# A change to a kernel

A Trainium2 kernel in raw Bass. Each change is traced through the code before it is run; then its result is given, and at the end why.

## The inputs

From the reference program:

~~~python
kernel_name = 'mk_prb_d1_jaxref_r8_6d6c79'
~~~

The reference program's inputs, by name, type and shape:

~~~text
L0_attn_x: float32 [4, 1024, 128]
L0_attn_in_proj_w: float32 [256, 128]
L0_attn_in_proj_b: float32 [256]
L0_attn_conv_w: float32 [128, 1, 4]
L0_attn_conv_b: float32 [128]
L0_attn_x_proj_w: float32 [96, 128]
L0_attn_x_proj_b: float32 [96]
L0_attn_dt_proj_w: float32 [128, 64]
L0_attn_dt_proj_b: float32 [128]
L0_attn_A_log: float32 [1, 16]
L0_attn_D_param: float32 [128]
L0_attn_out_proj_w: float32 [128, 128]
L0_attn_out_proj_b: float32 [128]
L0_attn_skip_proj_w: float32 [128, 128]
L0_attn_skip_proj_b: float32 [128]
L0_ffn_rms_w: float32 [128]
L0_ffn_gate_w: float32 [8, 128]
L0_ffn_W1: float32 [8, 128, 512]
L0_ffn_b1: float32 [8, 512]
L0_ffn_W2: float32 [8, 512, 128]
L0_ffn_b2: float32 [8, 128]
~~~

## The kernel

This version passes the check below. Parts that the changes do not touch are left out, as marked.

~~~python
from contextlib import ExitStack
import concourse.bass as bass
from concourse import mybir
F32 = mybir.dt.float32
BF16 = mybir.dt.bfloat16
I32 = mybir.dt.int32
ALU = mybir.AluOpType
ACT = mybir.ActivationFunctionType
AX_X = mybir.AxisListType.X
P = 128
B, T, D = 4, 1024, 128
N = 16
K = 4
R = 64
E, F = 8, 512
L = 512
HALVES = T // L
CH = B * HALVES
BPC = L // P
NB = CH * BPC
EC = P // N
UNITS = D // EC
UB = UNITS * HALVES
QUADS = 4
FC = F // P
TILES = NB + E - 1
TPB = TILES // (B - 1)
# ... lines 28 to 33 stand in the diff
HEAD = 4
assert HEAD <= UNITS
DVE_P = {15, 31, 14, 30}
DVE_P_LAST = {15, 31, 14, 30, 5, 7, 9, 11, 13, 17, 19, 21, 23, 25, 27, 29}
# ... lines 38 to 59 left out
def block_program(nc, x, w_in, w_x, w_dt, w_out, w_skip, w_gate, w_exp, b1b2, cols, out_b2,
# ... lines 61 to 64 left out
    with ExitStack() as ctx:
        def sb(name, shape, dt=F32):
            return ctx.enter_context(nc.sbuf_tensor(name, shape, dt))
        def sem(name):
            return ctx.enter_context(nc.semaphore(name))
        acc = sb("acc", [P, NB, D])
        dd = sb("dd", [P, CH, 2, L])
        xc = sb("xc", [P, CH, L])
        sres = sb("sres", [P, CH, L])
        hst = sb("hst", [P, UNITS, L])
        xr = hst[:, UNITS // 2:UNITS, :].rearrange("p u (j d) -> p (u j) d", d=D)
        dbu = sb("dbu", [P, RING_B, L])
        ch_ = sb("ch", [P, RING_P, L])
        brep = sb("brep", [P, HALVES, L])
        crep = sb("crep", [P, HALVES, L])
        parts = sb("parts", [P, 3, 2 * L], BF16)
        rest = sb("rest", [P, 2 * L])
        stack = sb("stack", [P, HALVES, 4, 2, L], BF16)
        y1 = sb("y1", [P, L])
        yg = sb("yg", [P, L])
        wst = sb("wst", [P, 2, 2 * F])
        bst = sb("bst", [3, 2, F + D], BF16)
        xs = sb("xs", [P, 2, D])
        xsT = sb("xsT", [P, P])
        th = sb("th", [P, F])
        hid = sb("hid", [P, 2, F])
# ... lines 91 to 101 stand in the diff
        ones = sb("ones", [P, P])
        sel = sb("sel", [P, P], BF16)
        red = sb("red", [P, 4, 32])
        win = sb("win", [P, 2 * D])
        wx = sb("wx", [P, R + 2 * P])
        wdt = sb("wdt", [R, D])
        wout = sb("wout", [P, D])
        wskip = sb("wskip", [P, D])
        wgate = sb("wgate", [P, E])
# ... lines 111 to 116 stand in the diff
        bbp = crep[0:E, :, :].bitcast(BF16).rearrange("p h t -> p (h t)")[:, 0:3 * (F + D)].rearrange("p (k f) -> p k f", k=3)
        stats = sb("stats", [P, NB, 6])
        mv = sb("mv", [P, NB, 2])
        sm = sb("sm", [P, 12, NB])
        rt = hst[:, 2:5, :].rearrange("p u l -> p (u l)").rearrange("p (k e j) -> p k e j", k=6, e=E)
        first = sb("first", [P, E, NB])
# ... lines 123 to 129 stand in the diff
        score = sb("score", [P, NB])
        zero = th
        bank = [ctx.enter_context(nc.psum_tensor(f"bank{i}", [P, 512], F32)) for i in range(8)]
        bank_d, bank_u, bank_y, bank_h, bank_m, bank_f = bank[0:2], bank[2:4], bank[4], bank[5], bank[6], bank[7]
        rows_in = nc.dram_tensor("rows_in", [TILES * P, D], F32, kind="Internal").ap()
        rows_out = nc.dram_tensor("rows_out", [TILES * P, D], F32, kind="Internal").ap()
        bias_parts = nc.dram_tensor("bias_parts", [E, 3, F + D], BF16, kind="Internal").ap()
        part_rows = nc.dram_tensor("part_rows", [D, 3, 2, L], BF16, kind="Internal").ap()
# ... lines 138 to 143 stand in the diff
        tile_x_in = [sem(f"tile_x_in{i}") for i in range(2)]
        tile_w1_in = [sem(f"tile_w1_in{i}") for i in range(2)]
        tile_w2_in = [sem(f"tile_w2_in{i}") for i in range(2)]
# ... lines 147 to 151 left out
        const_made = sem("const_made")
        zero_made = sem("zero_made")
        sel_made = sem("sel_made")
        expa_made = sem("expa_made")
        nega_made = sem("nega_made")
        gatew_made = sem("gatew_made")
        aggregated = sem("aggregated")
# ... lines 159 to 166 stand in the diff
        xt_copied = sem("xt_copied")
        skip_made = sem("skip_made")
        gate_made = sem("gate_made")
        skip_added = sem("skip_added")
        inx_made = sem("inx_made")
        inres_made = sem("inres_made")
        xin_copied = sem("xin_copied")
        tap_made = sem("tap_made")
        conv_step = sem("conv_step")
        pad_made = sem("pad_made")
        xc_made = sem("xc_made")
        sres_made = sem("sres_made")
# ... lines 179 to 184 stand in the diff
        delta_made = sem("delta_made")
        du_made = sem("du_made")
        route = sem("route")
        rexp_made = sem("rexp_made")
        rank_made = sem("rank_made")
        routed = sem("routed")
        bsplit = sem("bsplit")
# ... lines 192 to 203 left out
        hi_made = sem("hi_made")
        rest_made = sem("rest_made")
        mid_made = sem("mid_made")
        lo_made = sem("lo_made")
# ... lines 208 to 213 left out
        hidden = sem("hidden")
        tanh_made = sem("tanh_made")
        gated = sem("gated")
# ... lines 217 to 224 stand in the diff
        BANKS, GROUPS, SLOTS = 2, 2, 2
        CREDITS = [(scanned, BANKS), (mulb, BANKS), (reduced, GROUPS), (down, SLOTS), (hidden, SLOTS), (xs_turned, SLOTS),
                   (gated, 1), (acc_added, 1),
                   (y1_made, 1), (ys_copied, 1), (pool_p, NP), (dve_p, ND), (ys_stored[0], 16), (ys_stored[1], 16)]
        def dd_of(c):
            if isinstance(c, int):
                return dd[:, c, :, :].rearrange("p w t -> p (w t)")
            return dd[:, bass.ds(c, 1), :, :].rearrange("p a w t -> p (a w t)")
# ... lines 233 to 236 left out
        def blocks_of(c):
            if isinstance(c, int):
                return acc[:, BPC * c:BPC * c + BPC, :]
            return acc[:, bass.ds(c * BPC, BPC), :]
        block = ctx.enter_context(nc.Block())
        @block.sync
        def _(sp):
            for credited, n in CREDITS:
                sp.sem_inc(credited, n)
# ... lines 246 to 254 stand in the diff
                    continue
                sp.dma_start(dst[tuple(slice(None) for _ in dst.shape)], src).then_inc(consts_in, 16)
            sp.wait_ge(zero_made, 1)
            sp.dma_start(rows_in[0:TILES // 3 * P, :].rearrange("(n p) d -> p n d", p=P),
                         zero[:, 0:P].unsqueeze(1).broadcast_to([P, TILES // 3, P])).then_inc(rows_zeroed, 16)
            sp.dma_start(rows_in[TILES // 3 * P:2 * TILES // 3 * P, :].rearrange("(n p) d -> p n d", p=P),
                         zero[:, 0:P].unsqueeze(1).broadcast_to([P, TILES // 3, P])).then_inc(rows_zeroed, 16)
            sp.dma_start(rows_in[2 * TILES // 3 * P:, :].rearrange("(n p) d -> p n d", p=P),
                         zero[:, 0:P].unsqueeze(1).broadcast_to([P, TILES // 3, P])).then_inc(rows_zeroed, 16)
            sp.wait_ge(bsplit, 6)
            sp.dma_start(bias_parts, bbp[:, :, :]).then_inc(bias_stored, 16)
            def store_parts(c):
                sp.wait_ge(lo_made, c + 1)
                if not (isinstance(c, int) and c == 0):
                    sp.wait_ge(repd, UNITS * (c - 1) + 1)
                    sp.wait_ge(repu, UNITS * (c - 1) + 1)
                sp.dma_start(part_rows.rearrange("d k w t -> d (k w t)"),
                             parts[:, :, :].rearrange("p k t -> p (k t)")).then_inc(parts_stored, 16)
            def load_stack(c, h):
                sp.wait_ge(parts_stored, 16 * (c + 1))
# ... lines 275 to 280 left out
            sp.wait_ge(bias_stored, 16)
            sp.wait_ge(scattered, 16 * NB)
            sp.wait_ge(routed, 2)
            weights, biases = {}, {}
            def load_rows(b, i):
                t, s = b * TPB + i, i % 2
                sp.wait_ge(xs_turned, t + (1 if i else 2))
                sp.dma_start(xs[:, s, :], rows_in[bass.ds(t * P, P), :]).then_inc(tile_x_in[s], 16)
            def load_w1(b, i):
# ... lines 290 to 293 left out
                sp.wait_ge(hidden, t + (1 if i else 2))
                sp.dma_start(wst[:, s, 0:F], weights[i][:, 0:F]).then_inc(tile_w1_in[s], 16)
                sp.dma_start(bst[:, s, 0:F], biases[i][:, 0:F]).then_inc(tile_w1_in[s], 16)
            def load_w2(b, i):
                t, s = b * TPB + i, i % 2
                sp.wait_ge(down, t + (1 if i else 2))
                sp.dma_start(wst[:, s, F:], weights[i][:, F:]).then_inc(tile_w2_in[s], 16)
                sp.dma_start(bst[:, s, F:], biases[i][:, F:]).then_inc(tile_w2_in[s], 16)
            def store_rows(b, i):
                t, s = b * TPB + i, i % 2
                sp.wait_ge(ys_copied, t + 1 + 1)
                sp.dma_start(rows_out[bass.ds(t * P, P), :], ysb[:, s, :]).then_inc(ys_stored[s], 16)
# ... lines 306 to 328 left out
            for c in range(CH):
                sp.wait_ge(combined, BPC * (c + 1))
                if c == CH - 1:
                    sp.wait_ge(acc_added, CH + 1)
                sp.dma_start(out_blocks[:, BPC * c:BPC * c + BPC, :], acc[:, BPC * c:BPC * c + BPC, :]).then_inc(out_stored, 16)
            sp.wait_ge(out_stored, 16 * CH)
        @block.gpsimd
        def _(pool):
# ... lines 337 to 348 stand in the diff
            for j in range(NB):
                pool.indirect_dma_start(out=rows_in[:, :], out_offset=bass.IndirectOffsetOnAxis(ap=posi[:, j:j + 1], axis=0),
                                        in_=xr[:, j, :], in_offset=None).then_inc(scattered, 16)
            def split_rest(c):
                pool.wait_ge(hi_made, c + 1)
                pool.tensor_tensor(rest[:, :], dd_of(c), parts[:, 0, :], ALU.subtract).then_inc(rest_made, 1)
# ... lines 355 to 363 stand in the diff
                more = not (last and h == HALVES - 1)
                if u == SLOT_REST and more:
                    split_rest(c + 1)
                if u == SLOT_LO and more:
                    split_lo(c + 1)
                if w in (pool_last if last else pool_units):
# ... lines 370 to 372 left out
                    pool.tensor_tensor(ch_[:, u % RING_P, :], hst[:, u, :], crep[:, h, :], ALU.mult).then_inc(pool_p, 1)
# ... lines 374 to 380 left out
                        pool.indirect_dma_start(out=gat[:, j % GAT, :], out_offset=None, in_=rows_out[:, :],
                                                in_offset=bass.IndirectOffsetOnAxis(ap=posi[:, j:j + 1], axis=0)
                                                ).then_inc(gathered[j % GAT], 16)
# ... lines 384 to 438 stand in the diff
            def split_mid(c):
                act.wait_ge(rest_made, c + 1)
                act.activation(parts[:, 1, :], rest[:, :], ACT.Copy).then_inc(mid_made, 1)
            def brep_copy(c, h):
                act.wait_ge(brep_mm, c + 1)
                if not (isinstance(c, int) and c == 0):
                    act.wait_ge(mulb, UNITS * (c - 1) + 1 + BANKS)
                act.activation(brep[:, h, :], bank_f[:, :], ACT.Identity, bias=col[:, 6:7]).then_inc(brep_ready, 1)
            def crep_copy(c, h):
                act.wait_ge(crep_mm, c + 1)
                if not (isinstance(c, int) and c == 0):
                    act.wait_ge(reduced, 4 * (c - 1) + GROUPS)
                act.activation(crep[:, h, :], bank_f[:, :], ACT.Identity, bias=col[:, 7:8]).then_inc(crep_ready, 1)
# ... lines 452 to 463 stand in the diff
                act.wait_ge(xs_turned, b * TPB + i + 1 + SLOTS)
                act.activation(xsT[:, :], bank_m[:, 0:P], ACT.Copy, scale=rms).then_inc(xs_copied, 1)
            def half_tanh(b, i):
# ... lines 467 to 469 left out
                act.activation(th[:, :], bank_h[:, :], ACT.Tanh, scale=0.5).then_inc(tanh_made, 1)
            def copy_rows(b, i):
# ... lines 472 to 474 left out
                act.activation(ysb[:, s, :], bank_m[:, P:2 * P], ACT.Copy).then_inc(ys_copied, 1)
            def slot(b, w, first_one, last):
# ... lines 477 to 498 left out
                if more and u == SLOT_B:
                    brep_copy(c + 1, hn)
# ... lines 501 to 504 left out
        def _(dve):
            steps = [0]
            def stat(ins):
                steps[0] += 1
# ... lines 509 to 562 stand in the diff
                    dve.tensor_copy(xin[1][:, 0:K - 1], xin[0][:, L:L + K - 1]).then_inc(pad_made, 1)
                    dve.wait_ge(pad_made, 2 + c // 2)
                dve.wait_ge(tap_made, c + 1)
                for n, k in enumerate(range(K - 2, -1, -1)):
                    if n:
# ... lines 568 to 579 stand in the diff
                done[0] += 1
                ins.then_inc(route, 1)
                dve.wait_ge(route, done[0])
            def per_token(v):
                return v.unsqueeze(1).broadcast_to([P, E, NB])
# ... lines 585 to 593 stand in the diff
            step(dve.tensor_scalar(score[:, :], score[:, :], 0.5, None, ALU.mult))
            step(dve.scalar_tensor_tensor(out=rt[:, 2], in0=rt[:, 0], scalar=0.0, in1=first[:, :, :],
                                          op0=ALU.is_equal, op1=ALU.mult))
            step(dve.tensor_reduce(sm[:, 10, :], by_token(rt[:, 2]), AX_X, ALU.max))
# ... lines 598 to 606 stand in the diff
            step(dve.tensor_scalar(cnti[:, :], cnti[:, :], 7, 7, ALU.logical_shift_right, ALU.logical_shift_left))
            step(dve.tensor_copy(cnt[:, 1, :], cnti[:, :]))
            step(dve.tensor_tensor_scan(cnt[:, 2, :], ones[:, 0:E], cnt[:, 1, :], 0.0, ALU.mult, ALU.add))
            step(dve.tensor_tensor(cnt[:, 3, :], cnt[:, 2, :], cnt[:, 1, :], ALU.subtract))
            step(dve.tensor_tensor(rt[:, 5], within, rt[:, 4], ALU.add))
            step(dve.tensor_tensor(rt[:, 5], rt[:, 5], total, ALU.subtract))
            step(dve.tensor_tensor(rt[:, 5], rt[:, 5], cnt[:, 3, :].unsqueeze(2).broadcast_to([P, E, NB]), ALU.add))
            step(dve.tensor_tensor(rt[:, 5], rt[:, 5], rt[:, 3], ALU.mult))
            step(dve.tensor_reduce(sm[:, 10, :], by_token(rt[:, 5]), AX_X, ALU.add))
            dve.tensor_copy(posi[:, :], sm[:, 10, :]).then_inc(routed, 1)
# ... lines 617 to 639 stand in the diff
                dve.wait_ge(brep_ready, b * HALVES + h + 1)
                dve.tensor_tensor(dbu[:, w % RING_B, :], bank_u[w % 2][:, :], brep[:, h, :], ALU.mult).then_inc(mulb, 1)
            def scan(b, w, last):
# ... lines 643 to 652 left out
                if w == UNITS // 2:
                    dve.wait_ge(scattered, 16 * NB)
                start = hst[:, u, L - 1:L] if h else 0.0
                dve.tensor_tensor_scan(hst[:, u, :], bank_d[w % 2][:, :], dbu[:, w % RING_B, :], start,
                                       ALU.mult, ALU.add).then_inc(scanned, 1)
            drive(0, 0)
            drive(0, 1)
            def combine(j):
                dve.wait_ge(gathered[j % GAT], 16 * (j // GAT + 1))
                dve.scalar_tensor_tensor(out=acc[:, j, :], in0=gat[:, j % GAT, :], scalar=score[:, j:j + 1],
                                         in1=acc[:, j, :], op0=ALU.mult, op1=ALU.add).then_inc(combined, 1)
            def add_skip(c):
                dve.wait_ge(reduced, 4 * (c + 1) + GROUPS)
                dve.scalar_tensor_tensor(out=y1[:, :], in0=row_of(xc, c), scalar=col[:, 4:5], in1=bank_y[:, :],
                                         op0=ALU.mult, op1=ALU.add).then_inc(y1_made, 1)
            def gate_sum(c):
                dve.wait_ge(y1_made, c + 1 + 1)
                dve.wait_ge(proj_made, c)
                dve.tensor_tensor(yg[:, :], y1[:, :], row_of(sres, c), ALU.mult).then_inc(yg_made, 1)
            def add_projection(c):
                dve.wait_ge(proj_made, c + 1)
                dve.tensor_tensor(blocks_of(c), blocks_of(c), bank_f[:, :].rearrange("p (j d) -> p j d", d=D),
                                  ALU.add).then_inc(acc_added, 1)
            def slot(b, w, first_one, last):
# ... lines 677 to 689 left out
                if w in (DVE_P_LAST if last else DVE_P):
# ... lines 691 to 693 left out
                    dve.tensor_tensor(ch_[:, u % RING_P, :], hst[:, u, :], crep[:, h, :], ALU.mult).then_inc(dve_p, 1)
                if not last:
                    for i in range(TPB):
                        if w == slot_gate(i):
# ... lines 698 to 700 left out
                            dve.scalar_tensor_tensor(out=hid[:, i % 2, :], in0=th[:, :], scalar=1.0, in1=bank_h[:, :],
                                                     op0=ALU.add, op1=ALU.mult).then_inc(gated, 1)
# ... lines 703 to 710 left out
            add_skip(CH - 1)
            gate_sum(CH - 1)
            dve.wait_ge(combined, NB)
            add_projection(CH - 1)
        @block.tensor
        def _(pe):
            def turn(c):
                pe.wait_ge(xn_made, BPC * (c + 1))
# ... lines 719 to 737 stand in the diff
                if c >= 1:
                    pe.wait_ge(sres_made, c)
                pe.matmul(bank[6][:, :], win[:, D:2 * D], xt, start=True, stop=True).then_inc(inres_made, 1)
# ... lines 741 to 771 stand in the diff
                    pe.wait_ge(low_copied, CH)
                else:
                    pe.wait_ge(acc_added, c - 1 + 1)
                pe.matmul(bank_f[:, :], wx[:, R:R + P], row_of(xc, c), start=True, stop=True).then_inc(brep_mm, 1)
            def crep_matmul(c):
                pe.wait_ge(brep_ready, c + 1)
                pe.matmul(bank_f[:, :], wx[:, R + P:R + 2 * P], row_of(xc, c), start=True, stop=True).then_inc(crep_mm, 1)
            def rep_u(b, w):
# ... lines 780 to 785 left out
                pe.matmul(bank_u[w % 2][:, :], sel[rows, :], stack[rows, h, m, 1, :], start=True, stop=True,
                          tile_position=(32 * q, 0)).then_inc(repu, 1)
            def rep_d(b, w):
                h, u = divmod(w, UNITS)
                m, q = divmod(u, QUADS)
                pe.wait_ge(scanned, b * UB + w - 1 + BANKS)
                rows = slice(32 * q, 32 * q + 3 * EC)
                pe.matmul(bank_d[w % 2][:, :], sel[rows, :], stack[rows, h, m, 0, :], start=True, stop=True,
# ... lines 794 to 801 stand in the diff
                rep_d(0, w)
            rep_u(0, AHEAD)
            def reduce(b, h, m, last):
# ... lines 805 to 811 left out
                for q in range(QUADS):
                    mm = pe.matmul(bank_y[32 * q:32 * q + 32, :], red[:, m, :], ch_[:, (4 * m + q) % RING_P, :],
                                   start=(m == 0), stop=(m == 3), tile_position=(0, 32 * q))
                mm.then_inc(reduced, 1)
            def project(c):
                pe.wait_ge(yg_made, c + 1)
                pe.wait_ge(crep_ready, c + 2 if not isinstance(c, int) or c < CH - 1 else CH)
                for j in range(BPC):
                    mm = pe.matmul(bank_f[:, P * j:P * j + P], yg[:, P * j:P * j + P], wout[:, :], start=True, stop=True)
                mm.then_inc(proj_made, 1)
            def turn_rows(b, i):
# ... lines 823 to 825 left out
                pe.transpose(bank_m[:, 0:P], xs[:, s, :], ident[:, :]).then_inc(xs_turned, 1)
            def make_hidden(b, i):
# ... lines 828 to 831 left out
                for f in range(FC):
                    o = bank_h[:, P * f:P * f + P]
                    pe.matmul(o, bst[:, s, P * f:P * f + P], onesb[:, :], start=True, stop=False)
                    mm = pe.matmul(o, wst[:, s, P * f:P * f + P], xsT[:, :], start=False, stop=True)
                mm.then_inc(hidden, 1)
            def make_down(b, i):
# ... lines 838 to 843 left out
                for f in range(FC):
                    mm = pe.matmul(bank_m[:, P:2 * P], hid[:, s, P * f:P * f + P],
                                   wst[:, s, F + D * f:F + D * f + D], start=False, stop=(f == FC - 1))
                mm.then_inc(down, 1)
# ... lines 848 to 884 left out
def kernel(**inputs):
# ... lines 886 to 893 left out
    cols = np.stack([at("in_proj_b")[:D], at("in_proj_b")[D:], at("conv_b"), at("dt_proj_b"), at("D_param"),
# ... lines 895 to 899 left out
    sel = np.zeros((P, P), np.float32)
# ... lines 901 to 925 left out
~~~

## The check

Each version is built for the chip and then run in the instruction-level simulator with its race detector on. The run must end, and the outputs must be finite and agree with the reference within bounds. A version can fail by a data race, a semaphore race, a deadlock, NaN or inf, wrong values, a read of memory that it has not written, or a refusal by the build. The simulator fills memory that was never written with NaN and refuses most reads of bytes that still belong to an earlier tile. The race detector takes semaphore waits and drains, with what follows from them, as order. Queue order serves between TensorE's matmuls and transposes, except in the row-tile case below; on another engine it does not order a compute instruction's write after an earlier compute instruction's read, whatever the distance. It also counts as data races, when nothing orders them, two engines on one PSUM bank and 32-partition quadrant, reads included; two matmuls from different row tiles of one tiling mode into one bank and quadrant; and two Pool instructions in which different Q7 cores both read or both write the same 16 partitions, the cores being counted from each operand's start partition. A wait on an engine's compute instruction covers its earlier compute instructions. Most reads of SBUF or PSUM bytes last written under another tensor's name are refused, padding included.

## Change 1, to the kernel above

~~~diff
--- before.py
+++ after.py
@@ -28,6 +28,7 @@
 assert TPB * (B - 1) == TILES
 LN_EPS, RMS_EPS = 1e-5, 1e-6
 SOFTPLUS_CUT = 30.0
+ROOT_MAGIC = float(0x5F3759DF)
 RING_B, RING_P = 4, 8
 GAT = 4
 AHEAD = 2
@@ -91,11 +92,9 @@
         ysb = sb("ysb", [P, 2, D])
         xin = [dbu[:, 0:2, :].rearrange("p a l -> p (a l)")[:, 0:L + K - 1],
                dbu[:, 2:4, :].rearrange("p a l -> p (a l)")[:, 0:L + K - 1]]
+        xn = xr
         conv = [ch_[:, i, :] for i in range(2)]
         low = [ch_[0:R, 2 + i, :] for i in range(2)]
-        soft_z = [ch_[:, 4 + i, :] for i in range(2)]
-        soft_l = [ch_[:, 6 + i, :] for i in range(2)]
-        xn = [hst[:, i, :].rearrange("p (j d) -> p j d", d=D) for i in range(2)]
         gat = sb("gat", [P, GAT, D])
         ident = sb("ident", [P, P])
         strict = sb("strict", [P, P])
@@ -111,6 +110,7 @@
         col = sb("col", [P, 10 + K])
         lowb, rms, cw = col[0:R, 8:9], col[:, 9:10], col[:, 10:10 + K]
         ob = sb("ob", [2, D])
+        bias_rep = sb("bias_rep", [P, D])
         nega = sb("nega", [P, 2])
         onesb = sb("onesb", [3, P], BF16)
         bb = wst[0:E, :, :].rearrange("p s f -> p (s f)")[:, 0:3 * (F + D)].rearrange("p (k f) -> p k f", k=3)
@@ -123,7 +123,7 @@
         cnt = sb("cnt", [P, 6, E])
         cnti = sb("cnti", [P, E], I32)
         posi = sb("posi", [P, NB], I32)
-        tilec = sb("tilec", [1, TILES, E])
+        tilec = yg[0:1, 0:TILES * E].rearrange("p (t e) -> p t e", e=E)
         tcmp = y1[0:1, 0:TILES * E].rearrange("p (t e) -> p t e", e=E)
         tef = sb("tef", [1, TILES])
         tei = sb("tei", [1, TILES], I32)
@@ -138,6 +138,7 @@
         x_in = [sem(f"x_in{c}") for c in range(CH)]
         consts_in = sem("consts_in")
         gate_in = sem("gate_in")
+        proj_in = sem("proj_in")
         rows_zeroed = sem("rows_zeroed")
         bias_stored = sem("bias_stored")
         scattered = sem("scattered")
@@ -159,8 +160,10 @@
         score_made = sem("score_made")
         stat_made = sem("stat_made")
         small = sem("small")
-        ln_made = sem("ln_made")
-        rs_ready = sem("rs_ready")
+        rms_ready = sem("rms_ready")
+        bias_mm = sem("bias_mm")
+        bias_ready = sem("bias_ready")
+        bias_added = sem("bias_added")
         xn_made = sem("xn_made")
         xr_made = sem("xr_made")
         xt_turned = sem("xt_turned")
@@ -179,6 +182,7 @@
         low_made = sem("low_made")
         low_copied = sem("low_copied")
         dt_made = sem("dt_made")
+        x_made = sem("x_made")
         z_made = sem("z_made")
         e_made = sem("e_made")
         l_made = sem("l_made")
@@ -217,8 +221,9 @@
         down = sem("down")
         ys_copied = sem("ys_copied")
         combined = sem("combined")
-        CONSTS = [(win, w_in), (wx, w_x), (wdt, w_dt), (wout, w_out), (wskip, w_skip), (col, cols),
-                  (ob, out_b2), (strict, strict_in), (sel, None),
+        GATE_CONSTS = [(ident, ident_in), (wgate, w_gate), (col, cols)]
+        PROJ_CONSTS = [(win, w_in), (wskip, w_skip), (ob, out_b2)]
+        CONSTS = [(bb[:, 0, :], b1b2), (wx, w_x), (wdt, w_dt), (wout, w_out), (strict, strict_in), (sel, None),
                   (red, red_in), (first, first_in), (tilec, tile_in)]
         x_blocks = x.rearrange("b (n p) d -> p (b n) d", p=P)
         out_blocks = out.rearrange("b (n p) d -> p (b n) d", p=P)
@@ -246,9 +251,10 @@
             for c in range(CH):
                 sp.dma_start(acc[:, BPC * c:BPC * c + BPC, :], x_blocks[:, BPC * c:BPC * c + BPC, :]).then_inc(x_in[c], 16)
                 if c == 1:
-                    sp.dma_start(ident[:, :], ident_in).then_inc(gate_in, 16)
-                    sp.dma_start(wgate[:, :], w_gate).then_inc(gate_in, 16)
-                    sp.dma_start(bb[:, 0, :], b1b2).then_inc(gate_in, 16)
+                    for dst, src in GATE_CONSTS:
+                        sp.dma_start(dst[tuple(slice(None) for _ in dst.shape)], src).then_inc(gate_in, 16)
+                    for dst, src in PROJ_CONSTS:
+                        sp.dma_start(dst[tuple(slice(None) for _ in dst.shape)], src).then_inc(proj_in, 16)
             for dst, src in CONSTS:
                 if src is None:
                     sp.dma_start(rest[:, 0:P], sel_in).then_inc(consts_in, 16)
@@ -337,12 +343,27 @@
             pool.memset(zero[:, :], 0.0).then_inc(zero_made, 1)
             pool.memset(ones[:, :], 1.0).then_inc(const_made, 1)
             pool.memset(onesb[:, :], 1.0).then_inc(const_made, 1)
+            pool.wait_ge(bias_ready, 1)
             for c in range(CH):
-                pool.wait_ge(small, 12)
                 pool.wait_ge(xn_made, BPC * (c + 1))
-                pool.tensor_tensor(xr[:, BPC * c:BPC * c + BPC, :], xn[c % 2],
+                pool.tensor_tensor(blocks_of(c), blocks_of(c), bias_rep[:, :].unsqueeze(1).broadcast_to([P, BPC, D]),
+                                   ALU.add).then_inc(bias_added, 1)
+            pool.wait_ge(rms_ready, 1)
+            for c in range(CH):
+                pool.wait_ge(xt_turned, c + 1)
+                pool.tensor_tensor(xr[:, BPC * c:BPC * c + BPC, :], xr[:, BPC * c:BPC * c + BPC, :],
                                    sm[:, 9, BPC * c:BPC * c + BPC].unsqueeze(2).broadcast_to([P, BPC, D]),
                                    ALU.mult).then_inc(xr_made, 1)
+            def bias(n, ins):
+                ins.then_inc(bsplit, 1)
+                pool.wait_ge(bsplit, n)
+            pool.wait_ge(consts_in, 16 * len(CONSTS))
+            bias(1, pool.tensor_scalar(bb[:, 0, F:], bb[:, 0, F:], 2.0, None, ALU.mult))
+            bias(2, pool.tensor_copy(bbp[:, 0, :], bb[:, 0, :]))
+            bias(3, pool.tensor_tensor(bb[:, 1, :], bb[:, 0, :], bbp[:, 0, :], ALU.subtract))
+            bias(4, pool.tensor_copy(bbp[:, 1, :], bb[:, 1, :]))
+            bias(5, pool.tensor_tensor(bb[:, 2, :], bb[:, 1, :], bbp[:, 1, :], ALU.subtract))
+            bias(6, pool.tensor_copy(bbp[:, 2, :], bb[:, 2, :]))
             pool.wait_ge(xr_made, CH)
             pool.wait_ge(rows_zeroed, 48)
             pool.wait_ge(routed, 1)
@@ -355,9 +376,6 @@
             def split_lo(c):
                 pool.wait_ge(mid_made, c + 1)
                 pool.tensor_tensor(parts[:, 2, :], rest[:, :], parts[:, 1, :], ALU.subtract).then_inc(lo_made, 1)
-            pool.wait_ge(sel_made, 1)
-            split_rest(0)
-            split_lo(0)
             def slot(b, w, first_one, last):
                 h, u = divmod(w, UNITS)
                 c = b * HALVES + h
@@ -384,55 +402,66 @@
             batches(pool, slot)
         @block.scalar
         def _(act):
-            def rsqrt_guess(n, src, lg, guess):
-                act.wait_ge(small, n)
-                act.activation(lg, src, ACT.Ln).then_inc(ln_made, 1)
-                act.wait_ge(ln_made, 1 if n == 1 else 3)
-                act.activation(guess, lg, ACT.Exp, scale=-0.5).then_inc(ln_made, 1)
-            rsqrt_guess(1, sm[:, 0, :], sm[:, 1, :], sm[:, 2, :])
-            rsqrt_guess(8, sm[:, 5, :], sm[:, 6, :], sm[:, 7, :])
-            act.wait_ge(consts_in, 16 * len(CONSTS))
-            act.activation(nega[:, 0:1], col[:, 5:6], ACT.Exp).then_inc(expa_made, 1)
-            act.activation(sel[:, :], rest[:, 0:P], ACT.Copy).then_inc(sel_made, 1)
-            for c in range(CH):
+            def turned(c):
                 act.wait_ge(xt_turned, c + 1)
                 act.activation(dd[:, c, 1, :], bank[c % 2][:, :], ACT.Copy).then_inc(xt_copied, 1)
+            def halves(c):
                 act.wait_ge(inx_made, c + 1)
                 if c >= 2:
                     act.wait_ge(conv_step, 3 * (c - 1))
                     act.wait_ge(pad_made, 1 + c // 2)
                 act.activation(xin[c % 2][:, K - 1:], bank[5][:, :], ACT.Identity, bias=col[:, 0:1]).then_inc(xin_copied, 1)
+                act.wait_ge(inres_made, c + 1)
+                act.activation(sres[:, c, :], bank[6][:, :], ACT.Silu, bias=col[:, 1:2]).then_inc(sres_made, 1)
                 act.wait_ge(xin_copied, c + 1)
                 if c >= 2:
                     act.wait_ge(xc_made, c - 1)
                 act.activation(conv[c % 2], xin[c % 2][:, K - 1:], ACT.Identity, bias=col[:, 2:3],
                                scale=cw[:, K - 1:K]).then_inc(tap_made, 1)
-                act.wait_ge(inres_made, c + 1)
-                act.activation(sres[:, c, :], bank[6][:, :], ACT.Silu, bias=col[:, 1:2]).then_inc(sres_made, 1)
-                if c >= 1:
-                    act.wait_ge(conv_step, 3 * c)
-                    act.activation(xc[:, c - 1, :], conv[(c - 1) % 2], ACT.Silu).then_inc(xc_made, 1)
-            act.wait_ge(conv_step, 3 * CH)
-            act.activation(xc[:, CH - 1, :], conv[(CH - 1) % 2], ACT.Silu).then_inc(xc_made, 1)
-            act.wait_ge(route, 3)
-            act.activation(rt[:, 1], rt[:, 0], ACT.Exp).then_inc(rexp_made, 1)
-            def soft(c):
+            def convolved(c):
+                act.wait_ge(conv_step, 3 * (c + 1))
+                act.activation(xc[:, c, :], conv[c % 2], ACT.Silu).then_inc(xc_made, 1)
+            turned(0)
+            act.wait_ge(bias_mm, 1)
+            act.activation(bias_rep[:, :], bank[7][:, 0:D], ACT.Copy).then_inc(bias_ready, 1)
+            turned(1)
+            halves(0)
+            halves(1)
+            for c in range(2, CH):
+                turned(c)
+            convolved(0)
+            for c in range(2, CH):
+                halves(c)
+                convolved(c - 1)
+                if c == 2:
+                    act.wait_ge(route, 3)
+                    act.activation(rt[:, 1], rt[:, 0], ACT.Exp).then_inc(rexp_made, 1)
+                    act.activation(nega[:, 0:1], col[:, 5:6], ACT.Exp).then_inc(expa_made, 1)
+                    act.wait_ge(consts_in, 16 * len(CONSTS))
+                    act.activation(sel[:, :], rest[:, 0:P], ACT.Copy).then_inc(sel_made, 1)
+            convolved(CH - 1)
+            def exponential(c):
                 act.wait_ge(z_made, c + 1)
-                act.activation(soft_z[c % 2], soft_z[c % 2], ACT.Exp).then_inc(e_made, 1)
+                act.activation(dd[:, c, 0, :], dd[:, c, 0, :], ACT.Exp).then_inc(e_made, 1)
+            def logarithm(c):
                 act.wait_ge(e_made, c + 1)
-                if c >= 2:
-                    act.wait_ge(delta_made, c - 1)
-                act.activation(soft_l[c % 2], soft_z[c % 2], ACT.Ln, bias=1.0).then_inc(l_made, 1)
+                act.activation(dd[:, c, 0, :], dd[:, c, 0, :], ACT.Ln, bias=1.0).then_inc(l_made, 1)
             for c in range(CH):
                 act.wait_ge(low_made, c + 1)
                 if c >= 2:
                     act.wait_ge(dt_made, c - 1)
-                act.activation(low[c % 2], bank[7][0:R, :], ACT.Identity, bias=lowb).then_inc(low_copied, 1)
+                act.activation(low[c % 2], bank[6 + c % 2][0:R, :], ACT.Identity, bias=lowb).then_inc(low_copied, 1)
                 if c >= 1:
-                    soft(c - 1)
-            soft(CH - 1)
+                    act.wait_ge(dt_made, c)
+                    act.activation(dd[:, c - 1, 1, :], bank[(c - 1) % 2][:, :], ACT.Identity, bias=col[:, 3:4]).then_inc(x_made, 1)
+                if c >= 2:
+                    exponential(c - 2)
+            act.wait_ge(dt_made, CH)
+            act.activation(dd[:, CH - 1, 1, :], bank[(CH - 1) % 2][:, :], ACT.Identity, bias=col[:, 3:4]).then_inc(x_made, 1)
+            exponential(CH - 2)
+            exponential(CH - 1)
             def split_hi(c):
-                act.wait_ge(du_made, CH)
+                act.wait_ge(du_made, (1 if c == 0 else CH) if isinstance(c, int) else CH)
                 if not (isinstance(c, int) and c == 0):
                     act.wait_ge(parts_stored, 16 * c)
                 act.activation(parts[:, 0, :], dd_of(c), ACT.Copy).then_inc(hi_made, 1)
@@ -452,12 +481,17 @@
             def decay(b, w):
                 act.wait_ge(repd, b * UB + w + 1)
                 act.activation(bank_d[w % 2][:, :], bank_d[w % 2][:, :], ACT.Exp, scale=nega[:, 1:2]).then_inc(exped, 1)
-            act.wait_ge(nega_made, 1)
+            logarithm(0)
+            logarithm(1)
+            brep_copy(0, 0)
             split_hi(0)
-            brep_copy(0, 0)
+            logarithm(2)
             act.wait_ge(bias_stored, 16)
             crep_copy(0, 0)
             split_mid(0)
+            for c in range(3, CH):
+                logarithm(c)
+            act.wait_ge(nega_made, 1)
             decay(0, 0)
             decay(0, 1)
             def gain(b, i):
@@ -509,54 +543,44 @@
                 ins.then_inc(small, 1)
                 dve.wait_ge(small, steps[0])
             dve.memset(xin[0][:, 0:K - 1], 0.0).then_inc(pad_made, 1)
-            for j in range(NB):
-                if j % BPC == 0:
-                    dve.wait_ge(x_in[j // BPC], 16)
-                dve.bn_stats(stats[:, j, :], acc[:, j, :]).then_inc(stat_made, 1)
-            dve.wait_ge(stat_made, NB)
-            for j in range(NB):
-                dve.bn_aggr(mv[:, j, :], stats[:, j, :]).then_inc(aggregated, 1)
-            dve.wait_ge(aggregated, NB)
-            var = mv[:, :, 1]
-            stat(dve.tensor_scalar(sm[:, 0, :], var, LN_EPS, None, ALU.add))
-            def newton(value, guess, tmp, result):
-                stat(dve.tensor_tensor(tmp, guess, guess, ALU.mult))
-                stat(dve.tensor_tensor(tmp, tmp, value, ALU.mult))
-                stat(dve.tensor_scalar(tmp, tmp, -0.5, 1.5, ALU.mult, ALU.add))
-                stat(dve.tensor_tensor(result, guess, tmp, ALU.mult))
-            dve.wait_ge(ln_made, 2)
-            newton(sm[:, 0, :], sm[:, 2, :], sm[:, 3, :], sm[:, 4, :])
-            stat(dve.tensor_tensor(sm[:, 8, :], var, sm[:, 4, :], ALU.mult))
+            def inverse_root(value, result, tmp):
+                stat(dve.tensor_scalar(result.bitcast(I32), value.bitcast(I32), 1, None, ALU.logical_shift_right))
+                stat(dve.tensor_scalar(result.bitcast(I32), result.bitcast(I32), -1.0, ROOT_MAGIC, ALU.mult, ALU.add))
+                for _ in range(3):
+                    stat(dve.tensor_tensor(tmp, result, result, ALU.mult))
+                    stat(dve.scalar_tensor_tensor(out=tmp, in0=tmp, scalar=-0.5, in1=value, op0=ALU.mult, op1=ALU.mult))
+                    stat(dve.scalar_tensor_tensor(out=result, in0=tmp, scalar=1.5, in1=result, op0=ALU.add, op1=ALU.mult))
+            def statistics(lo, hi):
+                blocks = slice(BPC * lo, BPC * hi)
+                for j in range(BPC * lo, BPC * hi):
+                    if j % BPC == 0:
+                        dve.wait_ge(x_in[j // BPC], 16)
+                    dve.bn_stats(stats[:, j, :], acc[:, j, :]).then_inc(stat_made, 1)
+                dve.wait_ge(stat_made, BPC * hi)
+                for j in range(BPC * lo, BPC * hi):
+                    dve.bn_aggr(mv[:, j, :], stats[:, j, :]).then_inc(aggregated, 1)
+                dve.wait_ge(aggregated, BPC * hi)
+                stat(dve.tensor_scalar(sm[:, 0, blocks], mv[:, blocks, 1], LN_EPS, None, ALU.add))
+                inverse_root(sm[:, 0, blocks], sm[:, 4, blocks], sm[:, 3, blocks])
+            def normalise(c):
+                for j in range(BPC):
+                    n = BPC * c + j
+                    dve.tensor_scalar(xn[:, n, :], acc[:, n, :], mv[:, n, 0:1], sm[:, 4, n:n + 1],
+                                      ALU.subtract, ALU.mult).then_inc(xn_made, 1)
+            statistics(0, 1)
+            normalise(0)
+            statistics(1, 2)
+            normalise(1)
+            dve.wait_ge(gate_in, 16 * len(GATE_CONSTS))
+            dve.tensor_scalar(wgate[:, :], wgate[:, :], rms, None, ALU.mult).then_inc(gatew_made, 1)
+            statistics(2, CH)
+            for c in range(2, CH):
+                normalise(c)
+            stat(dve.tensor_tensor(sm[:, 8, :], mv[:, :, 1], sm[:, 4, :], ALU.mult))
             stat(dve.tensor_tensor(sm[:, 8, :], sm[:, 8, :], sm[:, 4, :], ALU.mult))
             stat(dve.tensor_scalar(sm[:, 5, :], sm[:, 8, :], RMS_EPS, None, ALU.add))
-            def normalise(c):
-                if c >= 2:
-                    dve.wait_ge(xt_turned, c - 1)
-                    dve.wait_ge(xr_made, c - 1)
-                for j in range(BPC):
-                    n = BPC * c + j
-                    dve.tensor_scalar(xn[c % 2][:, j, :], acc[:, n, :], mv[:, n, 0:1], sm[:, 4, n:n + 1],
-                                      ALU.subtract, ALU.mult).then_inc(xn_made, 1)
-            normalise(0)
-            dve.wait_ge(ln_made, 4)
-            newton(sm[:, 5, :], sm[:, 7, :], sm[:, 3, :], sm[:, 9, :])
-            normalise(1)
-            dve.wait_ge(gate_in, 48)
-            dve.wait_ge(consts_in, 16 * len(CONSTS))
-            dve.tensor_scalar(wgate[:, :], wgate[:, :], rms, None, ALU.mult).then_inc(gatew_made, 1)
-            made = [0]
-            def bias(ins):
-                made[0] += 1
-                ins.then_inc(bsplit, 1)
-                dve.wait_ge(bsplit, made[0])
-            bias(dve.tensor_scalar(bb[:, 0, F:], bb[:, 0, F:], 2.0, None, ALU.mult))
-            bias(dve.tensor_copy(bbp[:, 0, :], bb[:, 0, :]))
-            bias(dve.tensor_tensor(bb[:, 1, :], bb[:, 0, :], bbp[:, 0, :], ALU.subtract))
-            bias(dve.tensor_copy(bbp[:, 1, :], bb[:, 1, :]))
-            bias(dve.tensor_tensor(bb[:, 2, :], bb[:, 1, :], bbp[:, 1, :], ALU.subtract))
-            bias(dve.tensor_copy(bbp[:, 2, :], bb[:, 2, :]))
-            dve.wait_ge(expa_made, 1)
-            dve.tensor_scalar(nega[:, 1:2], nega[:, 0:1], -1.0, None, ALU.mult).then_inc(nega_made, 1)
+            inverse_root(sm[:, 5, :], sm[:, 9, :], sm[:, 3, :])
+            dve.tensor_copy(sm[:, 7, 0:1], sm[:, 9, 0:1]).then_inc(rms_ready, 1)
             def convolve(c):
                 if c % 2:
                     dve.wait_ge(xin_copied, c)
@@ -568,12 +592,13 @@
                         dve.wait_ge(conv_step, 3 * c + n)
                     dve.scalar_tensor_tensor(out=conv[c % 2], in0=xin[c % 2][:, k:k + L], scalar=cw[:, k:k + 1],
                                              in1=conv[c % 2], op0=ALU.mult, op1=ALU.add).then_inc(conv_step, 1)
-            for c in range(CH):
+            def add_skip_projection(c):
                 dve.wait_ge(skip_made, c + 1)
-                dve.tensor_tensor(acc[:, BPC * c:BPC * c + BPC, :], acc[:, BPC * c:BPC * c + BPC, :],
-                                  bank[2 + c % 2][:, :].rearrange("p (j d) -> p j d", d=D), ALU.add).then_inc(skip_added, 1)
-                if c + 2 < CH:
-                    normalise(c + 2)
+                dve.wait_ge(bias_added, c + 1)
+                dve.tensor_tensor(blocks_of(c), blocks_of(c), bank[2 + c % 2][:, :].rearrange("p (j d) -> p j d", d=D),
+                                  ALU.add).then_inc(skip_added, 1)
+            for c in range(2):
+                add_skip_projection(c)
                 convolve(c)
             done = [0]
             def step(ins):
@@ -585,9 +610,13 @@
             def by_token(v):
                 return v.rearrange("p e j -> p j e")
             dve.wait_ge(gate_made, CH)
+            dve.wait_ge(consts_in, 16 * len(CONSTS))
+            dve.wait_ge(const_made, 2)
             step(dve.tensor_tensor(rt[:, 0], bank[4][:, 0:NB * E].rearrange("p (j e) -> p e j", e=E), per_token(sm[:, 9, :]), ALU.mult))
             step(dve.tensor_reduce(sm[:, 10, :], by_token(rt[:, 0]), AX_X, ALU.max))
             step(dve.tensor_tensor(rt[:, 0], rt[:, 0], per_token(sm[:, 10, :]), ALU.subtract))
+            add_skip_projection(2)
+            convolve(2)
             dve.wait_ge(rexp_made, 1)
             step(dve.tensor_reduce(sm[:, 11, :], by_token(rt[:, 1]), AX_X, ALU.add))
             step(dve.reciprocal(score[:, :], sm[:, 11, :]))
@@ -598,9 +627,13 @@
             step(dve.tensor_tensor(rt[:, 3], rt[:, 2], per_token(sm[:, 10, :]), ALU.is_equal))
             one_hot = done[0]
             assert one_hot == 9
+            add_skip_projection(3)
+            convolve(3)
+            dve.wait_ge(expa_made, 1)
+            dve.tensor_scalar(nega[:, 1:2], nega[:, 0:1], -1.0, None, ALU.mult).then_inc(nega_made, 1)
             dve.wait_ge(rank_made, 1)
-            within = bank[2][:, 0:E * NB].rearrange("p (e j) -> p e j", e=E)
-            total = bank[2][:, E * NB:2 * E * NB].rearrange("p (e j) -> p e j", e=E)
+            within = bank[7][:, 0:E * NB].rearrange("p (e j) -> p e j", e=E)
+            total = bank[7][:, E * NB:2 * E * NB].rearrange("p (e j) -> p e j", e=E)
             for e in range(E):
                 step(dve.tensor_tensor_scan(rt[:, 4, e, :], ones[:, 0:NB], total[:, e, :], 0.0, ALU.mult, ALU.add))
             step(dve.tensor_scalar(cnti[:, :], rt[:, 4, :, NB - 1], float(P - 1), None, ALU.add))
@@ -617,23 +650,34 @@
             step(dve.tensor_tensor(tcmp[:, :, :], tilec[:, :, :], cnt[0:1, 2, :].unsqueeze(1).broadcast_to([1, TILES, E]), ALU.is_ge))
             step(dve.tensor_reduce(tef[:, :], tcmp[:, :, :], AX_X, ALU.add))
             dve.tensor_scalar(tei[:, :], tef[:, :], float(E - 1), None, ALU.min).then_inc(routed, 1)
-            def cut(c):
-                dve.wait_ge(dt_made, c + 1)
-                if c >= 2:
-                    dve.wait_ge(l_made, c - 1)
-                dve.tensor_scalar(soft_z[c % 2], bank[c % 2][:, :], col[:, 3:4], SOFTPLUS_CUT, ALU.add, ALU.min).then_inc(z_made, 1)
-            cut(0)
+            for c in range(4, CH):
+                add_skip_projection(c)
+                convolve(c)
             for c in range(CH):
-                if c + 1 < CH:
-                    cut(c + 1)
+                dve.wait_ge(x_made, c + 1)
+                dve.tensor_scalar(dd[:, c, 0, :], dd[:, c, 1, :], SOFTPLUS_CUT, None, ALU.min).then_inc(z_made, 1)
+            def delta(c):
                 dve.wait_ge(l_made, c + 1)
-                dve.scalar_tensor_tensor(out=dd[:, c, 0, :], in0=bank[c % 2][:, :], scalar=col[:, 3:4], in1=soft_l[c % 2],
-                                         op0=ALU.add, op1=ALU.max).then_inc(delta_made, 1)
-                if c >= 1:
-                    dve.wait_ge(delta_made, c)
-                    dve.tensor_tensor(dd[:, c - 1, 1, :], dd[:, c - 1, 0, :], xc[:, c - 1, :], ALU.mult).then_inc(du_made, 1)
-            dve.wait_ge(delta_made, CH)
-            dve.tensor_tensor(dd[:, CH - 1, 1, :], dd[:, CH - 1, 0, :], xc[:, CH - 1, :], ALU.mult).then_inc(du_made, 1)
+                dve.tensor_tensor(dd[:, c, 0, :], dd[:, c, 0, :], dd[:, c, 1, :], ALU.max).then_inc(delta_made, 1)
+            def delta_u(c):
+                dve.wait_ge(delta_made, c + 1)
+                dve.tensor_tensor(dd[:, c, 1, :], dd[:, c, 0, :], xc[:, c, :], ALU.mult).then_inc(du_made, 1)
+            delta(0)
+            delta_u(0)
+            delta(1)
+            delta_u(1)
+            dve.wait_ge(sel_made, 1)
+            dve.wait_ge(hi_made, 1)
+            dve.tensor_tensor(rest[:, :], dd_of(0), parts[:, 0, :], ALU.subtract).then_inc(rest_made, 1)
+            delta(2)
+            delta_u(2)
+            dve.wait_ge(mid_made, 1)
+            dve.tensor_tensor(parts[:, 2, :], rest[:, :], parts[:, 1, :], ALU.subtract).then_inc(lo_made, 1)
+            for c in range(3, CH):
+                delta(c)
+                if c > 3:
+                    delta_u(c - 1)
+            delta_u(CH - 1)
             def drive(b, w):
                 h, u = divmod(w, UNITS)
                 dve.wait_ge(repu, b * UB + w + 1)
@@ -719,19 +763,17 @@
                 if c >= 2:
                     pe.wait_ge(xt_copied, c - 1)
                 for j in range(BPC):
-                    mm = pe.transpose(bank[c % 2][:, P * j:P * j + P], xn[c % 2][:, j, :], ident[:, :])
+                    mm = pe.transpose(bank[c % 2][:, P * j:P * j + P], xn[:, BPC * c + j, :], ident[:, :])
                 mm.then_inc(xt_turned, 1)
-            pe.wait_ge(gate_in, 48)
-            turn(0)
-            for c in range(CH):
-                if c + 1 < CH:
-                    turn(c + 1)
-                if c == 0:
-                    pe.wait_ge(consts_in, 16 * len(CONSTS))
-                    pe.wait_ge(const_made, 2)
-                    pe.wait_ge(gatew_made, 1)
+            def gate_logits(c):
                 pe.wait_ge(xt_copied, c + 1)
+                for n in range(BPC * c, BPC * c + BPC):
+                    o = P * (n - BPC * c)
+                    mm = pe.matmul(bank[4][:, E * n:E * n + E], dd[:, c, 1, o:o + P], wgate[:, :], start=True, stop=True)
+                mm.then_inc(gate_made, 1)
+            def projections(c):
                 xt = dd[:, c, 1, :]
+                pe.wait_ge(xt_copied, c + 1)
                 if c >= 1:
                     pe.wait_ge(xin_copied, c)
                 pe.matmul(bank[5][:, :], win[:, 0:D], xt, start=True, stop=True).then_inc(inx_made, 1)
@@ -741,31 +783,50 @@
                 if c >= 2:
                     pe.wait_ge(skip_added, c - 1)
                 for j in range(BPC):
-                    o = bank[2 + c % 2][:, P * j:P * j + P]
-                    pe.matmul(o, ones[0:2, :], ob[:, :], start=True, stop=False)
-                    mm = pe.matmul(o, xt[:, P * j:P * j + P], wskip[:, :], start=False, stop=True)
+                    mm = pe.matmul(bank[2 + c % 2][:, P * j:P * j + P], xt[:, P * j:P * j + P], wskip[:, :],
+                                   start=True, stop=True)
                 mm.then_inc(skip_made, 1)
-                for j in range(BPC):
-                    n = BPC * c + j
-                    mm = pe.matmul(bank[4][:, E * n:E * n + E], xt[:, P * j:P * j + P], wgate[:, :], start=True, stop=True)
-                mm.then_inc(gate_made, 1)
-            pe.wait_ge(route, 9)
-            pe.wait_ge(skip_added, CH)
-            pe.matmul(bank[2][:, 0:E * NB], strict[:, :], rt[:, 3].rearrange("p e j -> p (e j)"), start=True, stop=True)
-            pe.matmul(bank[2][:, E * NB:2 * E * NB], ones[:, :], rt[:, 3].rearrange("p e j -> p (e j)"),
-                      start=True, stop=True).then_inc(rank_made, 1)
+            pe.wait_ge(gate_in, 16 * len(GATE_CONSTS))
+            turn(0)
+            pe.wait_ge(proj_in, 16 * len(PROJ_CONSTS))
+            pe.wait_ge(const_made, 2)
+            pe.matmul(bank[7][:, 0:D], ones[0:2, :], ob[:, :], start=True, stop=True).then_inc(bias_mm, 1)
+            turn(1)
+            projections(0)
+            projections(1)
+            pe.wait_ge(gatew_made, 1)
+            gate_logits(0)
+            gate_logits(1)
+            for c in range(2, CH):
+                turn(c)
+                if c >= 3:
+                    gate_logits(c - 1)
+            gate_logits(CH - 1)
+            for c in range(2, CH):
+                projections(c)
+                if c == 3:
+                    pe.wait_ge(route, 9)
+                    pe.wait_ge(bias_ready, 1)
+                    pe.wait_ge(consts_in, 16 * len(CONSTS))
+                    one_hot = rt[:, 3].rearrange("p e j -> p (e j)")
+                    pe.matmul(bank[7][:, 0:E * NB], strict[:, :], one_hot, start=True, stop=True)
+                    pe.matmul(bank[7][:, E * NB:2 * E * NB], ones[:, :], one_hot, start=True, stop=True).then_inc(rank_made, 1)
             def low_rank(c):
                 pe.wait_ge(xc_made, c + 1)
-                if c >= 1:
-                    pe.wait_ge(low_copied, c)
-                pe.matmul(bank[7][0:R, :], wx[:, 0:R], xc[:, c, :], start=True, stop=True).then_inc(low_made, 1)
+                if c == 0:
+                    pe.wait_ge(sres_made, CH)
+                if c == 1:
+                    pe.wait_ge(routed, 1)
+                if c >= 2:
+                    pe.wait_ge(low_copied, c - 1)
+                pe.matmul(bank[6 + c % 2][0:R, :], wx[:, 0:R], xc[:, c, :], start=True, stop=True).then_inc(low_made, 1)
             low_rank(0)
             for c in range(CH):
                 if c + 1 < CH:
                     low_rank(c + 1)
                 pe.wait_ge(low_copied, c + 1)
                 if c >= 2:
-                    pe.wait_ge(delta_made, c - 1)
+                    pe.wait_ge(x_made, c - 1)
                 pe.matmul(bank[c % 2][:, :], wdt[:, :], low[c % 2], start=True, stop=True).then_inc(dt_made, 1)
             def brep_matmul(c):
                 if isinstance(c, int) and c == 0:
@@ -794,8 +855,7 @@
                           tile_position=(32 * q, 0)).then_inc(repd, 1)
             brep_matmul(0)
             crep_matmul(0)
-            pe.wait_ge(du_made, CH)
-            pe.wait_ge(routed, 2)
+            pe.wait_ge(x_made, CH)
             pe.wait_ge(sel_made, 1)
             for w in range(AHEAD):
                 rep_u(0, w)
~~~

### Trace

1. Diff, in order.
- ROOT_MAGIC constant added.
- `xn = xr` (hst units 8..15); soft_z, soft_l and the old xn in hst 0..1 go.
- `bias_rep` [P,128] is new; tilec becomes a view of yg.
- Semaphores: ln_made and rs_ready go; proj_in, rms_ready, bias_mm, bias_ready, bias_added and x_made come.
- Constants split into GATE (3), PROJ (3) and CONSTS (9).
- Pool: adds bias_rep into acc, scales xr in place, does the bias split; split_rest(0) and split_lo(0) leave.
- ACT: reordered turned/halves/convolved; softplus in dd.
- DVE: integer-seeded inverse root; convolutions interleaved with routing; first rest/lo splits.
- PE: bias matmul and rank in bank 7; low rank in banks 6 and 7; end waits are x_made CH instead of du_made CH and routed 2.

2. Sizes. UNITS=16, CH=8, NB=32, TILES=39. xr is 8·512=4096=32·128 elements. tilec takes 39·8=312 of yg's 512. bias_rep adds 512 bytes per partition, the old tilec frees 1248. Six semaphores come and two go; the total is in left-out lines.

3. Inverse root. For value near 1, 0x3F800000>>1 = 0x1FC00000; times -1 plus the magic gives about 0x3F7759DF, near 0.966. The Trainium skill says VectorE arithmetic is fp32, with integers exact only below 2^24, so low bits are lost; it is only a seed, and three Newton steps follow. `tmp*-0.5*value`, then `(tmp+1.5)*result` is the right step. Each goes through `stat`, which waits on small. Shift and arithmetic stand in separate instructions.

4. Statistics and xn. statistics(0,1) waits x_in[0], stat_made 4, aggregated 4; (1,2) waits 8; the last waits 32. normalise writes xn[:, n, :] once per block, so no slot is reused. Does Pool overwrite xn before the transpose reads it? `pool.wait_ge(xt_turned, c + 1)` precedes the in-place product, and rms_ready follows the last write of sm[:,9]. The removed `small, 12` wait is replaced by that.

5. acc. Pool adds bias after `xn_made, BPC*(c+1)`, which covers DVE's statistics and normalise reads of that block. `bias_rep` is written by ACT before bias_ready. DVE's add_skip_projection waits `bias_added, c+1` and skip_made. Ordered both ways.

6. Constants. col now arrives on gate_in. ACT's first col read is in halves(0) after inx_made 1, and PE waited gate_in and proj_in before that matmul. DVE's cw reads follow its own `gate_in, 48`. win, wskip and ob are behind proj_in. strict follows `consts_in`; first and tilec are covered by DVE's new `consts_in`, ones by `const_made, 2`. wx, wdt and later ones follow consts_in on PE at c==3. yg is written first by gate_sum after y1_made, a later DVE instruction, so the tilec read is over.

7. Front-end progress. PE: turn 0, bias, turn 1, projections 0 and 1, logits 0 and 1, turn 2..7 with logits, projections 2..7. ACT: turned 0, bias copy, turned 1, halves 0 and 1, turned 2..7, convolved 0, halves 2. projections(1) needs xin_copied 1 and sres_made 1, both in halves(0). turn(2) needs xt_copied 1 and xn_made 12, which DVE reaches without ACT's later work. projections(2) needs skip_added 1: DVE gives it before waiting for gate_made.

8. Middle trip, c=2 and 3. ACT halves(2) needs conv_step 3 and pad_made 2 (convolve 0 and 1). convolved(1) needs conv_step 6. `route, 3` needs gate_made 8, issued before projections(2). DVE does block 2 while ACT does Exp. PE projections(3) needs xin_copied 3, sres_made 3, skip_added 2, then route 9, which follows rexp_made. Could route 9 starve DVE's block 3? skip_made 4 is issued before that wait, and tap_made 4 comes from halves(3), needing only inx_made 4. halves(4) needs conv_step 9 and pad_made 3, given by convolve(3) before rank_made is awaited. Late trip: projections(7) needs skip_added 6, given by block 5. No cycle.

9. Banks. Bank 7: bias copy, then rank after `bias_ready`, then low_rank(1) after `routed, 1` (after every within/total read), then brep after low_copied CH. Bank 6: low_rank(0) waits `sres_made, CH`, low_rank(2) low_copied 1. Banks 0 and 1: dt(0) follows low_copied 1, later than all ACT turned copies; dt(2) waits x_made 1. Bank 4 is read after all gate_made.

10. Softplus. ACT copies x to dd[:,c,1] after dt_made c+1, which covers PE's earlier xt reads. DVE caps into dd[:,c,0]; ACT Exp waits z_made, Ln waits e_made, DVE max waits l_made, product waits delta_made. Values give max(log(1+exp(min(x,30))), x). Exponentials 0..5 run in the loop, 6 and 7 after; delta_u covers 0, 1, 2, 3..6 and 7. low[c%2] is rewritten after dt_made c-1. PE's low_copied 3 needs no z, so the chain runs.

11. First split. split_hi(0) waits du_made 1. DVE rest waits sel_made and hi_made 1, so the sel staging in rest is spent. ACT split_mid waits rest_made 1, DVE lo waits mid_made 1, SP stores after lo_made 1. Can Pool's increments of rest_made or lo_made meet the first waits? Pool's split_rest(1) needs hi_made 2, which needs parts_stored 16, hence lo_made 1. Ordered. ACT's crep_copy sits between hi and mid, waiting bias_stored: Pool's bias chain needs xr steps and consts only. No cycle.

12. Bias split on Pool. All operands start at partition 0 with E=8, one Q7 core; each step waits bsplit n, SP waits 6. bbp lies in crep, which ACT writes only after bias_stored.

13. Lost `du_made, CH` and `routed, 2` on PE. rep_u writes banks 2 and 3, last read by DVE's add_skip_projection. rep_u's data is stack, loaded after parts_stored, after DVE's lo_made, which comes after those reads; rep_u's own stack wait is in left-out lines. Banks 0 and 1 are covered by `x_made, CH`. rt in hst is rewritten by scans after DVE's delta_made waits; PE's rt read ended at rank_made, and scans over xr wait scattered.

14. No fault found. Riskiest access: rep_u into banks 2 and 3 without du_made CH, closed by `sp.wait_ge(lo_made, c + 1)` and the stack load's `parts_stored` wait. Second is the two-engine use of rest_made and lo_made, closed by parts_stored. The forecast is a pass, with residual doubt over the integer operands and left-out waits.

Verdict before the run: it passes the check (chance of passing: 84 in 100).

### Result

The version passed the check.

## Why change 1 passed

A near version failed with a data race:

~~~text
RaceCondition: Single-core race (core 0)
READ(first) without proper synchronization with prior op WRITE(first) that updates consts_in to 128, but this READ only waited on consts_in >= 0. The prior op is SDMA packets on HWDGE queue of SP (qSPDynamicHW) engines 0,1,2,3,4,5,6,7,8,9,10,11,12,13,14,15 (#21 on engine 0).
Prior Instruction I-87 :  SP DMACopy out=[dt.float32@first_set:[[256, 128], [1, 256]]] in=[dt.float32@in_first_dram_set:[[256, 128], [1, 256]]] queue=qSPDynamicHW mode=Copy oob_is_err=True cce_op=AluOpType.bypass single_packet=False ant_dge_precooked=True  update:S[consts_in]+=16
[cut]
~~~

From that version to this one:

~~~diff
--- before.py
+++ after.py
@@ -611,4 +611,6 @@
                 return v.rearrange("p e j -> p j e")
             dve.wait_ge(gate_made, CH)
+            dve.wait_ge(consts_in, 16 * len(CONSTS))
+            dve.wait_ge(const_made, 2)
             step(dve.tensor_tensor(rt[:, 0], bank[4][:, 0:NB * E].rearrange("p (j e) -> p e j", e=E), per_token(sm[:, 9, :]), ALU.mult))
             step(dve.tensor_reduce(sm[:, 10, :], by_token(rt[:, 0]), AX_X, ALU.max))
~~~

The change could most easily have broken at DVE's read of the routing constant `first`. The old DVE waited `consts_in` before scaling `wgate`, and the old PE waited it before the logits, so `gate_made` carried it. Of the semaphores for loaded or memset constants, PE now waits only `gate_in`, `proj_in` and `const_made` before the logits, and DVE only `gate_in` before it scales `wgate`. `gate_made` therefore no longer implies that `first` has landed. `rexp_made` does not either, since ACT increments it before its own `consts_in` wait.

The line that keeps it right is `dve.wait_ge(consts_in, 16 * len(CONSTS))` after `gate_made`. It asks for 16·9 = 144, the full count. Without the two added waits the near version was refused: READ(first) "only waited on consts_in >= 0" against the DMA that takes the count to 128. `first` is the eighth entry, and 8·16 = 128. The reader is not named; it is likely the `scalar_tensor_tensor` with `in1=first[:, :, :]`. The other added wait, `const_made`, is not what the message concerns: PE already waits `const_made` 2 before the logits.

The rule that decides it is the check's: waits, with what follows from them, make order. The Trainium skill agrees that a DMA's data counts as landed only at the full increment.

On a chip. No chip run of this version is shown, and a pass in the simulator leaves that open.

The trace in hindsight. The forecast was right. Step 6 decided it: "first and tilec are covered by DVE's new `consts_in`". Step 14 ranked `rep_u` and the shared increments as riskiest; the near run points to `first`.

Step 8 is false in "needing only inx_made 4": `halves(3)` also waits `conv_step` 6, `pad_made` 2, `inres_made` 4, `xin_copied` 4 and `xc_made` 2, all reachable. It also credits `conv_step` 9 to `convolve(3)`: with three steps per block `convolve(2)` reaches 9, and `convolve(3)` gives the `pad_made` 3. Both come before the `rank_made` wait, so the conclusion holds.

Step 11 is false in "needs xr steps and consts only": earlier on Pool's queue stand the waits on `bias_ready` 1 and `xn_made` up to 32, also reachable.

Step 13 rested partly on left-out lines for `rep_u`'s stack wait; step 2 formed no space total. The pass settles both doubts, and that about the integer operands, for this check only.

To carry over. When a change splits or moves a wait on loaded constants, list every engine that relied on it, also through another engine's semaphore, and find the line that orders each constant's DMA before its first read.
